# A change to a kernel

A Trainium2 kernel in raw Bass. Each change is traced through the code before it is run; then its result is given, and at the end why.

## The inputs

From the reference program:

~~~python
kernel_name = 'mk_xattn_seq_d4_seqx_r8_913f70'
~~~

The reference program's inputs, by name, type and shape:

~~~text
x: float32 [4, 512, 128]
ctx_2048: float32 [4, 77, 256]
mask_S_fk1: float32 [512]
mask_S_fk0: float32 [512]
L0_xattn_Wq: float32 [128, 1024]
L0_xattn_Wk: float32 [256, 1024]
L0_xattn_Wv: float32 [256, 1024]
L0_xattn_Wo: float32 [1024, 128]
L0_xattn_bo: float32 [128]
L0_xattn_token_indices_A: int32 [2]
L0_xattn_token_indices_B: int32 [2]
L1_xattn_wq: float32 [128, 128]
L1_xattn_wk: float32 [256, 32]
L1_xattn_wv: float32 [256, 32]
L1_xattn_wo: float32 [128, 128]
L1_xattn_norm_w: float32 [128]
L2_xattn_Wq: float32 [128, 1024]
L2_xattn_Wk: float32 [256, 1024]
L2_xattn_Wv: float32 [256, 1024]
L2_xattn_Wo: float32 [1024, 128]
L2_xattn_bo: float32 [128]
L2_xattn_token_indices_A: int32 [2]
L2_xattn_token_indices_B: int32 [2]
L3_xattn_Wq: float32 [128, 1024]
L3_xattn_Wk: float32 [256, 1024]
L3_xattn_Wv: float32 [256, 1024]
L3_xattn_Wo: float32 [1024, 128]
L3_xattn_bo: float32 [128]
L3_xattn_token_indices_A: int32 [2]
L3_xattn_token_indices_B: int32 [2]
~~~

## The kernel

This version passes the check below. Lines that stand in the diff are not repeated here, as marked.

~~~python
from contextlib import ExitStack
import concourse.bass as bass
from concourse import mybir
F32 = mybir.dt.float32
F32R = mybir.dt.float32r
I32 = mybir.dt.int32
ALU = mybir.AluOpType
ACT = mybir.ActivationFunctionType
AX = mybir.AxisListType
LAYERS = 4
BATCH, SEQ, C = 4, 512, 128
KEYS, CTX = 77, 256
HEADS, HDIM = 16, 64
INNER = HEADS * HDIM
P = 128
TILES = BATCH * SEQ // P
TPB = SEQ // P
HK = HEADS * KEYS
BK = BATCH * KEYS
CHUNKS = [(c * P, min(P, HK - c * P)) for c in range((HK + P - 1) // P)]
QUADS = [CHUNKS[0:4], CHUNKS[4:8], CHUNKS[8:10]]
NQ = len(QUADS)
HPB = 4
HALF = 2 * HPB
OUT_PARTS = [(0, 3), (3, 6), (6, 8), (8, 10)]
KC = CTX // P
PAIRS = INNER // P
# ... lines 28 to 73 stand in the diff
        xT_hi = sb("xT_hi", [P, BATCH, SEQ], F32R)
        xT_lo = sb("xT_lo", [P, BATCH, SEQ], F32R)
        ones = sb("ones", [P, 1])
# ... lines 77 to 83 stand in the diff
        wq_sb = sb("wq_sb", [P, INNER])
        wk_sb = sb("wk_sb", [P, KC, INNER])
        wv_sb = sb("wv_sb", [P, KC, INNER])
        wo_sb = sb("wo_sb", [P, PAIRS, C])
        wqT = sb("wqT", [P, PAIRS, C])
        m_hi = sb("m_hi", [P, BATCH, HEADS, KEYS], F32R)
        m_lo = sb("m_lo", [P, BATCH, HEADS, KEYS], F32R)
        vwT = sb("vwT", [P, BATCH, HEADS, KEYS])
        kT = vwT[:, 0:2].rearrange("p b h k -> p (b h k)").rearrange("p (c n) -> p c n", n=BK)
        vw = sb("vw", [P, BATCH, len(CHUNKS), C])
        vT = vw[:, 0:2].rearrange("p b c n -> p (b c n)")[:, 0:PAIRS * BK].rearrange("p (c n) -> p c n", n=BK)
        prob = sb("prob", [P, RING, HK])
        mx = sb("mx", [P, RING, HEADS])
        tot = sb("tot", [P, RING, HEADS])
        rec = sb("rec", [P, RING, HEADS])
        pT = sb("pT", [P, 2, len(CHUNKS), SEQ])
        used = [0]
        def scratch(*shape):
            size = 1
            for n in shape:
                size *= n
            at = used[0]
            used[0] += size
            flat = pT[0:KEYS, 1].rearrange("p c n -> p (c n)")[:, at:at + size]
            if len(shape) == 1:
# ... lines 109 to 120 stand in the diff
        in_b = scratch(LAYERS)
        not_b = scratch(LAYERS)
        in_a = scratch(LAYERS)
        marked = scratch(LAYERS)
# ... lines 125 to 137 stand in the diff
        s_ready = sem("s_ready")
        s_marked = sem("s_marked")
        s_cum_mm = sem("s_cum_mm")
        s_order = sem("s_order")
        s_ind_mm = sem("s_ind_mm")
# ... lines 143 to 149 stand in the diff
        s_wqs = sem("s_wqs")
        s_wqT_mm, s_wqT_act, s_wqT_dve = sem("s_wqT_mm"), sem("s_wqT_act"), sem("s_wqT_dve")
        s_ctx_mm, s_ctx_act, s_ctx_dve = sem("s_ctx_mm"), sem("s_ctx_act"), sem("s_ctx_dve")
# ... lines 153 to 166 stand in the diff
        out_dram = out.rearrange("b (t p) c -> p (b t) c", p=P)
        block = stack.enter_context(nc.Block())
        def by_head(ap):
            return ap.rearrange("p (h k) -> p h k", k=KEYS)
        def by_batch(bank):
            return bank[:, 0:BK].rearrange("p (b k) -> p b k", k=KEYS)
        def half_banks(h):
            return ps[:, 2 * h:2 * h + 2, 0:HPB * KEYS].rearrange("p a (h k) -> p a h k", k=KEYS)
        def walk(schedule, l, does):
            for step, n, later in schedule:
                if step in does:
                    does[step](l + later, n)
        def run(engine, does):
            walk(FIRST, -1, does)
            with engine.Fori(0, LAYERS - 1) as l:
                walk(LAYER, l, does)
            walk(LAST, LAYERS - 1, does)
        def first(l):
# ... lines 185 to 218 stand in the diff
                             start=True, stop=True).then_inc(s_cum_mm, 1)
            pe.wait_ge(s_order, 1)
            for l in range(LAYERS):
                for side in range(2):
                    at = (2 * l + side) * MARKED
                    mm = nc.tensor.matmul(ps[:, 5, at:at + MARKED], sides[:, l, side], order[:, l, 0:MARKED],
                                          start=True, stop=True)
            mm.then_inc(s_ind_mm, 1)
# ... lines 227 to 251 stand in the diff
                    pe.wait_ge(s_wqT_dve, l + 1)
                else:
                    pe.wait_ge(s_k, l * PAIRS + c)
                for kc in range(KC):
# ... lines 256 to 262 stand in the diff
                                          start=(kc == 0), stop=(kc == KC - 1))
                mm.then_inc(s_v_mm, 1)
            def m(l, c):
                pe.wait_ge(s_k, l * PAIRS + (c + 1))
                for h in (2 * c, 2 * c + 1):
                    r = HDIM * (h % 2)
                    if h >= 2:
                        pe.wait_ge(s_mlo, l * HEADS + (h - 1))
                    nc.tensor.matmul(ps[:, 2 + h % 2, 0:BK], wqT[r:r + HDIM, c], kT[r:r + HDIM, c],
# ... lines 272 to 285 stand in the diff
                for t in range(TILES):
                    mm = nc.tensor.matmul(ps[:, OUT_BANK, t:t + 1], xsq[:, t // TPB, (t % TPB) * P:(t % TPB + 1) * P],
                                          ones[:], start=True, stop=True)
# ... lines 289 to 304 stand in the diff
                if t == 0:
                    pe.wait_ge(s_mlo, l * HEADS + HEADS)
                    pe.wait_ge(s_v, l * PAIRS + PAIRS)
                if j == 0:
                    pe.wait_ge(s_xlo, l * BATCH + (b + 1))
                hi, lo = xT_hi[:, b, j * P:(j + 1) * P], xT_lo[:, b, j * P:(j + 1) * P]
                for half in range(2):
                    if t >= 1:
                        pe.wait_ge(s_shift, l * (2 * TILES) + (2 * t + half - 1))
                    for i in range(2):
                        n, h0 = 2 * half + i, HALF * half + HPB * i
                        bank = ps[:, n, 0:HPB * KEYS]
                        cols_hi = m_hi[:, b, h0:h0 + HPB].rearrange("p h k -> p (h k)")
                        cols_lo = m_lo[:, b, h0:h0 + HPB].rearrange("p h k -> p (h k)")
                        nc.tensor.matmul(bank, hi, cols_hi, start=True, stop=False)
                        nc.tensor.matmul(bank, hi, cols_lo, start=False, stop=False)
                        mm = nc.tensor.matmul(bank, lo, cols_hi, start=False, stop=True)
# ... lines 322 to 337 stand in the diff
                if part % TPB == 0:
                    pe.wait_ge(s_pT, l * (NQ * TILES) + NQ * TPB * (b + 1))
# ... lines 340 to 346 stand in the diff
                                          start=(c == 0), stop=(c == len(CHUNKS) - 1))
                if part % TPB == TPB - 1:
                    mm.then_inc(s_out, 1)
            def final(l, b):
# ... lines 351 to 374 stand in the diff
                nc.scalar.copy(wqT[:, 0:4].rearrange("p c n -> p (c n)"), ps[:, 0]).then_inc(s_wqT_act, 1)
                act.wait_ge(s_ctx_mm, l * 2 + 1)
                nc.scalar.copy(ctxT[:, 0], ps[:, 2, 0:BK]).then_inc(s_ctx_act, 1)
            def kv(l, c):
                act.wait_ge(s_k_mm, l * PAIRS + (c + 1))
                nc.scalar.copy(kT[:, c], ps[:, 0, 0:BK]).then_inc(s_k, 1)
            def m(l, c):
                for h in (2 * c, 2 * c + 1):
# ... lines 383 to 396 stand in the diff
                act.wait_ge(s_shift, l * (2 * TILES) + 2 * (t + 1))
                nc.scalar.activation(prob[:, t % RING], prob[:, t % RING], ACT.Exp, scale=inv[:, t:t + 1]
                                     ).then_inc(s_exp, 1)
            def keep_pT(l, t):
                b, j = t // TPB, t % TPB
                if j == 0 and b >= 2:
                    act.wait_ge(s_out, l * BATCH + (b - 1))
                if t == 0 and not first(l):
                    act.wait_ge(s_out, l * BATCH)
                for q in range(NQ):
                    n = NQ * t + q
                    act.wait_ge(s_pT_mm, l * (NQ * TILES) + (n + 1))
                    copy_quad(nc.scalar.copy, pT[:, b % 2, :, j * P:(j + 1) * P], q, ps[:, TURN_BANK + q]
                              ).then_inc(s_pT, 1)
            def final(l, b):
                if b % 2 == 0:
                    act.wait_ge(s_fin_mm, b + 1)
# ... lines 414 to 421 stand in the diff
            def chain(ins):
# ... lines 423 to 429 stand in the diff
            chain(last)
            chain(nc.vector.tensor_tensor(hit[:, 0], hit[:, 0], hit[:, 1], ALU.max))
            nc.vector.tensor_tensor(in_b, hit[:, 0, :, 2], hit[:, 0, :, 3], ALU.max)
            chain(nc.vector.tensor_tensor(in_a, hit[:, 0, :, 0], hit[:, 0, :, 1], ALU.max))
            chain(nc.vector.tensor_scalar(not_b, in_b, -1.0, 1.0, ALU.mult, ALU.add))
            chain(nc.vector.tensor_tensor(in_a, in_a, not_b, ALU.mult))
            nc.vector.tensor_tensor(marked, in_a, in_b, ALU.add).then_inc(s_marked, 1)
            dve.wait_ge(s_marked, 1)
            chain(nc.vector.tensor_scalar(plain, marked, -1.0, 1.0, ALU.mult, ALU.add))
            nc.vector.tensor_copy(sides[:, :, 0], in_a.unsqueeze(2).to_broadcast([KEYS, LAYERS, P]))
            nc.vector.tensor_copy(sides[:, :, 1], in_b.unsqueeze(2).to_broadcast([KEYS, LAYERS, P]))
            dve.wait_ge(s_cum_mm, 1)
            nc.vector.tensor_tensor(slot[:, 0], ps[0:KEYS, 4, 0:LAYERS], marked, ALU.mult)
            chain(nc.vector.scalar_tensor_tensor(slot[:, 1], ps[0:KEYS, 4, LAYERS:2 * LAYERS], key_sb[:, 0:1], plain,
                                                 ALU.add, ALU.mult))
            chain(nc.vector.tensor_tensor(slot[:, 2], slot[:, 0], slot[:, 1], ALU.add))
# ... lines 446 to 456 stand in the diff
            dve.wait_ge(s_ind, 1)
            def token_bias(l):
                wide = [P, TPB, MARKED]
                for side, to in ((0, bias_a), (1, bias)):
                    last = nc.vector.tensor_tensor(to[:], side_bias[:, side].unsqueeze(2).to_broadcast(wide),
                                                   in_place[:, bass.ds(l, 1), side].to_broadcast(wide), ALU.mult)
                last.then_inc(s_bias, 1)
# ... lines 464 to 470 stand in the diff
                nc.vector.tensor_copy(wqT[:, 4:8].rearrange("p c n -> p (c n)"), ps[:, 1]).then_inc(s_wqT_dve, 1)
                dve.wait_ge(s_ctx_mm, l * 2 + 2)
                nc.vector.tensor_copy(ctxT[:, 1], ps[:, 3, 0:BK]).then_inc(s_ctx_dve, 1)
            def kv(l, c):
                dve.wait_ge(s_v_mm, l * PAIRS + (c + 1))
                nc.vector.tensor_copy(vT[:, c], ps[:, 1, 0:BK]).then_inc(s_v, 1)
            def m(l, c):
                for h in (2 * c, 2 * c + 1):
# ... lines 479 to 511 stand in the diff
                if t >= RING:
                    dve.wait_ge(s_pT_mm, l * (NQ * TILES) + NQ * (t - RING + 1))
                for half in range(2):
# ... lines 515 to 553 stand in the diff
            def normalise(l, t):
                pool.wait_ge(s_rec, l * TILES + (t + 1))
# ... lines 556 to 562 stand in the diff
    for c in range(4 * q + len(full), min(4 * q + 4, len(CHUNKS))):
        rows, at = CHUNKS[c][1], (c - 4 * q) * P
        last = copy(dst[0:rows, c], bank[0:rows, at:at + P])
    return last
def lay_out(inputs):
    import numpy as np
    def heads64(w, axis):
        shape = list(w.shape)
        shape[axis:axis + 1] = [HEADS, HDIM]
        full = np.zeros(shape, w.dtype)
        small = list(w.shape)
        small[axis:axis + 1] = [HEADS, w.shape[axis] // HEADS]
        at = [slice(None)] * len(shape)
        at[axis + 1] = slice(0, w.shape[axis] // HEADS)
        full[tuple(at)] = w.reshape(small)
        shape = list(w.shape)
        shape[axis] = INNER
        return full.reshape(shape)
    def repeated(w):
        kv = 4
        d = w.shape[1] // kv
        return np.repeat(w.reshape(w.shape[0], kv, d), HEADS // kv, axis=1).reshape(w.shape[0], HEADS * d)
    big = ("L0_xattn_", "L2_xattn_", "L3_xattn_")
    a = {k: np.asarray(v) for k, v in inputs.items()}
    def stack(name, one):
        return np.stack([a[big[0] + name], one, a[big[1] + name], a[big[2] + name]])
    d = {"x": a["x"], "ctx": a["ctx_2048"]}
    d["wq"] = stack("Wq", heads64(a["L1_xattn_wq"], 1))
    d["wk"] = stack("Wk", heads64(repeated(a["L1_xattn_wk"]), 1))
    d["wv"] = stack("Wv", heads64(repeated(a["L1_xattn_wv"]), 1))
    d["wo"] = stack("Wo", heads64(a["L1_xattn_wo"], 0))
    zeros, ones = np.zeros((C,), np.float32), np.ones((C,), np.float32)
    plain, normed = (HDIM ** -0.5, 0.0, 1.0), (8 ** -0.5, 1.0 / C, 1e-5)
    small = np.zeros((P, LAYERS, 5), np.float32)
# ... lines 597 to 614 stand in the diff
    import concourse.bacc as bacc
    from concourse.bass_utils import run_bass_kernel_spmd
    nc = bacc.Bacc("TRN2", target_bir_lowering=False, num_devices=1)
    arrays, aps = {}, {}
    for name, value in lay_out(inputs).items():
        value = np.ascontiguousarray(value)
        arrays[f"in_{name}"] = value
        aps[name] = nc.dram_tensor(f"in_{name}", value.shape, mybir.dt.from_np(value.dtype), kind="ExternalInput").ap()
    out = nc.dram_tensor("out_x", (BATCH, SEQ, C), F32, kind="ExternalOutput").ap()
    build(nc, out=out, **aps)
    result = run_bass_kernel_spmd(nc, [arrays], core_ids=[0])
    return result.results[0]["out_x"]
~~~

## The check

Each version is built for the chip and then run in the instruction-level simulator with its race detector on. The run must end, and the outputs must be finite and agree with the reference within bounds. A version can fail by a data race, a semaphore race, a deadlock, NaN or inf, wrong values, a read of memory that it has not written, or a refusal by the build. The simulator fills memory that was never written with NaN and refuses most reads of bytes that still belong to an earlier tile. The race detector takes semaphore waits and drains, with what follows from them, as order. Queue order serves between TensorE's matmuls and transposes, except in the row-tile case below; on another engine it does not order a compute instruction's write after an earlier compute instruction's read, whatever the distance. It also counts as data races, when nothing orders them, two engines on one PSUM bank and 32-partition quadrant, reads included; two matmuls from different row tiles of one tiling mode into one bank and quadrant; and two Pool instructions in which different Q7 cores both read or both write the same 16 partitions, the cores being counted from each operand's start partition. A wait on an engine's compute instruction covers its earlier compute instructions. Most reads of SBUF or PSUM bytes last written under another tensor's name are refused, padding included.

## Change 1, to the kernel above

~~~diff
--- before.py
+++ after.py
@@ -28,46 +28,53 @@
 SUPPRESS = 20.0
 RING = 4
 MARKED = 4
-N_WDMA = 7
-N_CONST = 9
 NORM_W, SCALE, MEAN, EPS, BO = range(5)
 TURN_BANK, OUT_BANK = 4, 7
-def tile_step(s):
-    steps = [("residual", s // TPB - 2)] if s >= 8 and s % TPB == 0 else []
-    steps += [("scores", s + 3)] if s + 3 < TILES else []
-    steps += [("softmax", s + 2)] if s + 2 < TILES else []
-    steps += [("output", s - TPB)] if s >= TPB else []
-    steps += [("turn", s)]
-    steps += [("split", s // TPB - 2)] if s >= 8 and s % TPB == 1 else []
-    return steps
 def now(*steps):
     return [(step, n, 0) for step, n in steps]
 def ahead(*steps):
     return [(step, n, 1) for step, n in steps]
-REST = ahead(("norm", 0), ("scores", 0), ("w", 0), ("w", 1), ("w", 2), ("scores", 1), ("w", 3), ("w", 4), ("softmax", 0),
-             ("w", 5), ("w", 6), ("scores", 2), ("w", 7), ("vw", 0), ("softmax", 1), ("vw", 1), ("vw", 2), ("vw", 3))
-FIRST = (ahead(("scale", 0), ("turn_w", 0), ("kv", 0), ("kv", 1))
-         + [x for c in range(PAIRS) for x in (ahead(("kv", c + 1)) if 1 <= c < PAIRS - 1 else []) + ahead(("m", c))]
+def tile_step(s, *beside):
+    steps = [("scores", s + 3)] if s + 3 < TILES else []
+    steps += [("normalise", s + 1)] if 0 <= s + 1 < TILES else []
+    steps += [("shift", s + 3)] if s + 3 < TILES else []
+    steps += [("exp", s + 2)] if 0 <= s + 2 < TILES else []
+    steps += [("residual", s // TPB - 2)] if s >= 8 and s % TPB == 0 else []
+    steps += list(beside)
+    steps += [("turn", s)] if s >= 0 else []
+    steps += [("output", s - TPB)] if s >= TPB else []
+    steps += [("split", s // TPB - 2)] if s >= 8 and s % TPB == 1 else []
+    return steps
+REST = ahead(*tile_step(-3, ("norm", 0), ("w", 0), ("w", 1)), *tile_step(-2, ("w", 2), ("w", 3), ("w", 4)),
+             *tile_step(-1, ("w", 5), ("w", 6), ("w", 7)))
+FIRST = (ahead(("scale", 0), ("turn_w", 0), ("kv", 0), ("kv", 1), ("m", 0))
+         + [x for c in range(1, PAIRS)
+            for x in (ahead(("kv", c + 1)) if c < PAIRS - 1 else []) + ahead(("m", c))
+            + (ahead(("turn_x", c - 3)) if 3 <= c < 3 + BATCH else [])]
          + REST)
+TILE_STEPS = [x for s in range(13) for x in tile_step(s, *([("vw", s)] if s < BATCH else []))]
 LAYER = (
-    [x for s in range(13) for x in now(*tile_step(s)) + (ahead(("scale", 0)) if s == 10 else [])]
-    + now(("output", 9)) + ahead(("turn_w", 0)) + now(("softmax", 15), ("turn", 13), ("split", 1)) + ahead(("kv", 0))
-    + now(("output", 10), ("turn", 14)) + ahead(("kv", 1)) + now(("output", 11), ("turn", 15))
-    + ahead(("m", 0), ("kv", 2)) + now(("residual", 2), ("output", 12)) + ahead(("m", 1), ("kv", 3))
+    now(*TILE_STEPS) + ahead(("scale", 0)) + now(*tile_step(13)) + ahead(("turn_w", 0))
+    + now(*tile_step(14)) + ahead(("kv", 0)) + now(*tile_step(15)) + ahead(("kv", 1))
+    + now(("residual", 2)) + ahead(("m", 0), ("kv", 2)) + now(("output", 12)) + ahead(("m", 1), ("kv", 3))
     + now(("split", 2), ("output", 13)) + ahead(("m", 2), ("kv", 4)) + now(("output", 14))
     + ahead(("m", 3), ("kv", 5)) + now(("output", 15)) + ahead(("m", 4), ("kv", 6))
-    + now(("residual", 3), ("split", 3)) + ahead(("m", 5), ("kv", 7), ("m", 6), ("m", 7)) + REST)
-LAST = [x for s in range(TILES) for x in now(*tile_step(s)) if x[0] != "split"] + now(
-    ("residual", 2), ("output", 12), ("output", 13), ("final", 0), ("output", 14), ("final", 1),
-    ("output", 15), ("final", 2), ("residual", 3), ("final", 3))
-def build(nc, x, ctx, wq, wk, wv, wo, small, idx, masks, ident, key, keys, before, upto, out):
+    + now(("residual", 3)) + ahead(("m", 5), ("kv", 7)) + now(("split", 3)) + ahead(("m", 6), ("m", 7)) + REST)
+LAST = now(*[x for x in TILE_STEPS if x[0] != "split"]) + now(
+    *[x for s in (13, 14, 15) for x in tile_step(s) if x[0] != "split"],
+    ("residual", 2), ("final", 0), ("output", 12), ("output", 13), ("final", 1), ("output", 14), ("final", 2),
+    ("output", 15), ("residual", 3), ("final", 3))
+def build(nc, x, ctx, wq, wk, wv, wo, vectors, idx, ranks, out):
     with ExitStack() as stack:
         def sb(name, shape, dt=F32):
             return stack.enter_context(nc.sbuf_tensor(name, shape, dt))
         def sem(name):
             return stack.enter_context(nc.semaphore(name))
         ps = stack.enter_context(nc.psum_tensor("ps", [P, 8, 512], F32))
-        ident_sb = sb("ident_sb", [P, P])
+        vectors_sb = sb("vectors_sb", [P, P + 5 * LAYERS + 2 * TPB])
+        ident_sb = vectors_sb[:, 0:P]
+        small_sb = vectors_sb[:, P:P + 5 * LAYERS].rearrange("p (l n) -> p l n", n=5)
+        mask_sb = vectors_sb[:, P + 5 * LAYERS:].rearrange("p (s j) -> p s j", j=TPB)
         x_sb = sb("x_sb", [P, TILES, C])
         xsq = x_sb[:].rearrange("p (b j) c -> p b (j c)", b=BATCH)
         xT = sb("xT", [P, BATCH, SEQ])
@@ -77,7 +84,7 @@
         halfs = sb("halfs", [P, TILES])
         msum = sb("msum", [P, TILES])
         inv = sb("inv", [P, TILES])
-        small_sb = sb("small_sb", [P, LAYERS, 5])
+        bo_now = sb("bo_now", [P, 1])
         rowscale = sb("rowscale", [P, LAYERS])
         ctx_sb = sb("ctx_sb", [KEYS, BATCH, CTX])
         ctxT = sb("ctxT", [P, KC, BK])
@@ -109,12 +116,15 @@
                 return flat
             names = "abc"[:len(shape)]
             return flat.rearrange(f"p ({' '.join(names)}) -> p {' '.join(names)}", **dict(zip(names, shape)))
-        mask_sb = sb("mask_sb", [P, 2, TPB])
         side_bias = sb("side_bias", [P, 2, TPB])
         in_place = sb("in_place", [P, LAYERS, 2, MARKED])
         bias_a = sb("bias_a", [P, TPB, MARKED])
         bias = sb("bias", [P, TPB, MARKED])
-        key_sb = scratch(2)
+        ranks_sb = scratch(2 + 3 * KEYS)
+        key_sb = ranks_sb[:, 0:2]
+        keys_sb = ranks_sb[:, 2:2 + KEYS]
+        before_sb = ranks_sb[:, 2 + KEYS:2 + 2 * KEYS]
+        upto_sb = ranks_sb[:, 2 + 2 * KEYS:]
         idx_sb = sb("idx_sb", [KEYS, LAYERS, 4], I32)
         idx_f = scratch(LAYERS, 4)
         hit = scratch(2, LAYERS, 4)
@@ -125,13 +135,12 @@
         plain = scratch(LAYERS)
         slot = scratch(3, LAYERS)
         sides = scratch(LAYERS, 2, P)
-        keys_sb = scratch(KEYS)
-        before_sb = scratch(KEYS)
-        upto_sb = scratch(KEYS)
         order = sb("order", [KEYS, LAYERS, KEYS])
+        s_idx = sem("s_idx")
         s_const = sem("s_const")
+        s_ctx = sem("s_ctx")
         s_x = sem("s_x")
-        s_weights = sem("s_weights")
+        s_wq, s_wk, s_wv, s_wo = sem("s_wq"), sem("s_wk"), sem("s_wv"), sem("s_wo")
         s_stored = sem("s_stored")
         s_half = sem("s_half")
         s_setup = sem("s_setup")
@@ -143,7 +152,7 @@
         s_ind = sem("s_ind")
         s_bias = sem("s_bias")
         s_biased = sem("s_biased")
-        s_xT_mm, s_xT_act, s_xT_dve = sem("s_xT_mm"), sem("s_xT_act"), sem("s_xT_dve")
+        s_xT_mm, s_xT_act = sem("s_xT_mm"), sem("s_xT_act")
         s_xhi, s_xlo = sem("s_xhi"), sem("s_xlo")
         s_xsq = sem("s_xsq")
         s_norm_mm, s_msum, s_inv = sem("s_norm_mm"), sem("s_msum"), sem("s_inv")
@@ -153,14 +162,16 @@
         s_k_mm, s_k = sem("s_k_mm"), sem("s_k")
         s_v_mm, s_v = sem("s_v_mm"), sem("s_v")
         s_m_mm, s_mhi, s_mlo = sem("s_m_mm"), sem("s_mhi"), sem("s_mlo")
-        s_w_mm, s_w_act, s_w_dve = sem("s_w_mm"), sem("s_w_act"), sem("s_w_dve")
-        s_vw_mm, s_vw_act, s_vw_dve = sem("s_vw_mm"), sem("s_vw_act"), sem("s_vw_dve")
+        s_w_mm, s_w = sem("s_w_mm"), sem("s_w")
+        s_vw_mm, s_vw = sem("s_vw_mm"), sem("s_vw")
         s_scores = sem("s_scores")
         s_max = sem("s_max")
         s_shift = sem("s_shift")
         s_exp, s_sum, s_rec, s_prob = sem("s_exp"), sem("s_sum"), sem("s_rec"), sem("s_prob")
         s_pT_mm, s_pT = sem("s_pT_mm"), sem("s_pT")
         s_out = sem("s_out")
+        s_bo = sem("s_bo")
+        s_biased_out = sem("s_biased_out")
         s_resid = sem("s_resid")
         s_fin_mm, s_fin = sem("s_fin_mm"), sem("s_fin")
         x_dram = x.rearrange("b (t p) c -> p (b t) c", p=P)
@@ -185,34 +196,23 @@
             return isinstance(l, int) and l == 0
         @block.sync
         def _(sp):
-            for b in range(BATCH):
-                sp.dma_start(x_sb[:, TPB * b:TPB * (b + 1)], x_dram[:, TPB * b:TPB * (b + 1)]).then_inc(s_x, 16)
             for l in range(LAYERS):
                 if l >= 1:
-                    sp.wait_ge(s_wqs, l)
+                    sp.wait_ge(s_wqT_mm, 2 * l)
                     sp.wait_ge(s_w_mm, l * HEADS)
-                sp.dma_start(wq_sb[:], wq[l]).then_inc(s_weights, 16)
-                wk_l = wk[l].rearrange("(k p) n -> p k n", p=P)
-                wv_l = wv[l].rearrange("(k p) n -> p k n", p=P)
-                sp.dma_start(wk_sb[:, 0], wk_l[:, 0]).then_inc(s_weights, 16)
-                sp.dma_start(wk_sb[:, 1], wk_l[:, 1]).then_inc(s_weights, 16)
-                sp.dma_start(wv_sb[:, 0], wv_l[:, 0]).then_inc(s_weights, 16)
-                sp.dma_start(wv_sb[:, 1], wv_l[:, 1]).then_inc(s_weights, 16)
-                wo_l = wo[l].rearrange("(c p) n -> p c n", p=P)
-                sp.dma_start(wo_sb[:, 0:4], wo_l[:, 0:4]).then_inc(s_weights, 16)
-                sp.dma_start(wo_sb[:, 4:8], wo_l[:, 4:8]).then_inc(s_weights, 16)
+                sp.dma_start(wq_sb[:], wq[l]).then_inc(s_wq, 16)
+                sp.dma_start(wk_sb[:], wk[l].rearrange("(k p) n -> p k n", p=P)).then_inc(s_wk, 16)
+                sp.dma_start(wv_sb[:], wv[l].rearrange("(k p) n -> p k n", p=P)).then_inc(s_wv, 16)
+                if l == 0:
+                    sp.dma_start(x_sb[:], x_dram).then_inc(s_x, 16)
+                sp.dma_start(wo_sb[:], wo[l].rearrange("(c p) n -> p c n", p=P)).then_inc(s_wo, 16)
             for b in range(BATCH):
                 sp.wait_ge(s_fin, b + 1)
                 sp.dma_start(out_dram[:, TPB * b:TPB * (b + 1)], x_sb[:, TPB * b:TPB * (b + 1)]).then_inc(s_stored, 16)
             sp.wait_ge(s_stored, 16 * BATCH)
         @block.tensor
         def _(pe):
-            pe.wait_ge(s_const, 16 * N_CONST)
-            pe.wait_ge(s_x, 16 * BATCH)
-            for b in range(BATCH):
-                for j in range(TPB):
-                    mm = nc.tensor.transpose(ps[:, b, j * P:(j + 1) * P], x_sb[:, TPB * b + j], ident_sb[:])
-                mm.then_inc(s_xT_mm, 1)
+            pe.wait_ge(s_idx, 32)
             pe.wait_ge(s_marked, 1)
             nc.tensor.matmul(ps[0:KEYS, 4, 0:LAYERS], before_sb, marked, start=True, stop=True)
             nc.tensor.matmul(ps[0:KEYS, 4, LAYERS:2 * LAYERS], upto_sb, marked,
@@ -227,25 +227,33 @@
             def turn_w(l, _):
                 pe.wait_ge(s_wqs, l + 1)
                 if first(l):
-                    pe.wait_ge(s_xT_act, 2)
-                    pe.wait_ge(s_xT_dve, 2)
+                    pe.wait_ge(s_const, 16)
                 else:
                     pe.wait_ge(s_shift, l * (2 * TILES) - 1)
                 for half in range(2):
                     for i in range(4):
                         c = 4 * half + i
-                        mm = nc.tensor.transpose(ps[:, half, i * P:(i + 1) * P], wq_sb[:, c * P:(c + 1) * P], ident_sb[:])
+                        mm = nc.tensor.transpose(ps[:, half, i * P:(i + 1) * P], wq_sb[:, c * P:(c + 1) * P], ident_sb)
                     mm.then_inc(s_wqT_mm, 1)
-                if not first(l):
+                if first(l):
+                    pe.wait_ge(s_ctx, 16)
+                else:
                     pe.wait_ge(s_shift, l * (2 * TILES))
                 for kc in range(KC):
                     for b in range(BATCH):
                         mm = nc.tensor.matmul(ps[:, 2 + kc, b * KEYS:(b + 1) * KEYS], ctx_sb[:, b, kc * P:(kc + 1) * P],
                                               order[:, l], start=True, stop=True)
                     mm.then_inc(s_ctx_mm, 1)
+            def turn_x(_, b):
+                if b == 0:
+                    pe.wait_ge(s_x, 16)
+                    pe.wait_ge(s_ind, 1)
+                for j in range(TPB):
+                    mm = nc.tensor.transpose(ps[:, 4 + b, j * P:(j + 1) * P], x_sb[:, TPB * b + j], ident_sb)
+                mm.then_inc(s_xT_mm, 1)
             def kv(l, c):
                 if c == 0:
-                    pe.wait_ge(s_weights, (l + 1) * (16 * N_WDMA))
+                    pe.wait_ge(s_wk, (l + 1) * 16)
                     pe.wait_ge(s_ctx_act, l + 1)
                     pe.wait_ge(s_ctx_dve, l + 1)
                     pe.wait_ge(s_wqT_act, l + 1)
@@ -256,7 +264,9 @@
                     mm = nc.tensor.matmul(ps[:, 0, 0:BK], wk_sb[:, kc, c * P:(c + 1) * P], ctxT[:, kc],
                                           start=(kc == 0), stop=(kc == KC - 1))
                 mm.then_inc(s_k_mm, 1)
-                if c >= 1:
+                if c == 0:
+                    pe.wait_ge(s_wv, (l + 1) * 16)
+                else:
                     pe.wait_ge(s_v, l * PAIRS + c)
                 for kc in range(KC):
                     mm = nc.tensor.matmul(ps[:, 1, 0:BK], wv_sb[:, kc, c * P:(c + 1) * P], ctxT[:, kc],
@@ -272,14 +282,15 @@
                                      start=True, stop=True).then_inc(s_m_mm, 1)
             def w(l, c):
                 if c == 0:
+                    pe.wait_ge(s_wo, (l + 1) * 16)
                     pe.wait_ge(s_v, l * PAIRS + PAIRS)
+                    if first(l):
+                        pe.wait_ge(s_xT_act, 4)
                 for h in (2 * c, 2 * c + 1):
                     r = HDIM * (h % 2)
-                    if h >= 2:
-                        pe.wait_ge(s_w_act if h % 2 else s_w_dve, l * PAIRS + c)
-                    if first(l) and h < 2:
-                        pe.wait_ge(s_ind, 1)
-                    nc.tensor.matmul(ps[:, 4 + h % 2, 0:BK], wo_sb[r:r + HDIM, c], vT[r:r + HDIM, c],
+                    if h >= 3:
+                        pe.wait_ge(s_w, l * HEADS + (h - 2))
+                    nc.tensor.matmul(ps[:, TURN_BANK + h % 3, 0:BK], wo_sb[r:r + HDIM, c], vT[r:r + HDIM, c],
                                      start=True, stop=True).then_inc(s_w_mm, 1)
             def norm(l, _):
                 pe.wait_ge(s_xsq, (l + 1) * BATCH)
@@ -289,16 +300,14 @@
                 mm.then_inc(s_norm_mm, 1)
             def vw_turn(l, b):
                 if b == 0:
-                    pe.wait_ge(s_w_act, l * PAIRS + PAIRS)
-                    pe.wait_ge(s_w_dve, l * PAIRS + PAIRS)
+                    pe.wait_ge(s_w, l * HEADS + HEADS)
                 flat = vwT[:, b].rearrange("p h k -> p (h k)")
                 for q, quad in enumerate(QUADS):
-                    f = NQ * b + q
-                    if f >= 3:
-                        pe.wait_ge(s_vw_act if f % 2 else s_vw_dve, l * 6 + (f - 1) // 2)
+                    if b >= 1:
+                        pe.wait_ge(s_pT, l * (NQ * TILES) + (NQ * (b - 1) + q + 1))
                     for i, (at, n) in enumerate(quad):
-                        mm = nc.tensor.transpose(ps[0:n, TURN_BANK + f % 3, i * P:(i + 1) * P], flat[:, at:at + n],
-                                                 ident_sb[:])
+                        mm = nc.tensor.transpose(ps[0:n, TURN_BANK + q, i * P:(i + 1) * P], flat[:, at:at + n],
+                                                 ident_sb)
                     mm.then_inc(s_vw_mm, 1)
             def scores(l, t):
                 b, j = t // TPB, t % TPB
@@ -322,16 +331,15 @@
                     mm.then_inc(s_scores, 1)
             def turn(l, t):
                 pe.wait_ge(s_prob, l * TILES + (t + 1))
-                if t == 0:
-                    pe.wait_ge(s_vw_act, l * 6 + 6)
-                    pe.wait_ge(s_vw_dve, l * 6 + 6)
                 for q, quad in enumerate(QUADS):
                     n = NQ * t + q
-                    if t >= 1:
+                    if t < BATCH:
+                        pe.wait_ge(s_vw, l * (NQ * BATCH) + (n + 1))
+                    else:
                         pe.wait_ge(s_pT, l * (NQ * TILES) + (n - 2))
                     for i, (at, rows) in enumerate(quad):
                         mm = nc.tensor.transpose(ps[0:rows, TURN_BANK + q, i * P:(i + 1) * P],
-                                                 prob[:, t % RING, at:at + rows], ident_sb[:])
+                                                 prob[:, t % RING, at:at + rows], ident_sb)
                     mm.then_inc(s_pT_mm, 1)
             def output(l, part):
                 b = part // TPB
@@ -340,7 +348,7 @@
                     if b == 0:
                         pe.wait_ge(s_msum, l + 1)
                     else:
-                        pe.wait_ge(s_resid, l * BATCH + b)
+                        pe.wait_ge(s_biased_out, l * BATCH + b)
                 for c in range(*OUT_PARTS[part % TPB]):
                     rows = CHUNKS[c][1]
                     mm = nc.tensor.matmul(ps[:, OUT_BANK], vw[0:rows, b, c], pT[0:rows, b % 2, c],
@@ -351,24 +359,27 @@
                 pe.wait_ge(s_resid, LAYERS * BATCH - BATCH + b + 1)
                 pe.wait_ge(s_shift, LAYERS * 2 * TILES)
                 for j in range(TPB):
-                    mm = nc.tensor.transpose(ps[:, b, j * P:(j + 1) * P], xT[:, b, j * P:(j + 1) * P], ident_sb[:])
+                    mm = nc.tensor.transpose(ps[:, b, j * P:(j + 1) * P], xT[:, b, j * P:(j + 1) * P], ident_sb)
                 mm.then_inc(s_fin_mm, 1)
-            run(pe, {"turn_w": turn_w, "kv": kv, "m": m, "w": w, "norm": norm, "vw": vw_turn,
+            run(pe, {"turn_x": turn_x, "turn_w": turn_w, "kv": kv, "m": m, "w": w, "norm": norm, "vw": vw_turn,
                      "scores": scores, "turn": turn, "output": output, "final": final})
         @block.scalar
         def _(act):
-            for dst, src in ((idx_sb[:], idx), (key_sb, key), (keys_sb, keys), (ident_sb[:], ident),
-                             (small_sb[:], small), (before_sb, before), (upto_sb, upto),
-                             (ctx_sb[:], ctx.rearrange("b k d -> k b d")), (mask_sb[:], masks)):
-                act.dma_start(dst, src).then_inc(s_const, 16)
-            for b in (0, 2):
+            act.dma_start(idx_sb[:], idx).then_inc(s_idx, 16)
+            act.dma_start(ranks_sb, ranks).then_inc(s_idx, 16)
+            act.dma_start(ctx_sb[:], ctx.rearrange("b k d -> k b d")).then_inc(s_ctx, 16)
+            act.dma_start(vectors_sb[:], vectors).then_inc(s_const, 16)
+            def turn_x(_, b):
                 act.wait_ge(s_xT_mm, b + 1)
-                nc.scalar.copy(xT[:, b], ps[:, b]).then_inc(s_xT_act, 1)
+                nc.scalar.copy(xT[:, b], ps[:, 4 + b]).then_inc(s_xT_act, 1)
+                act.wait_ge(s_xT_act, b + 1)
+                nc.scalar.copy(xT_hi[:, b], xT[:, b]).then_inc(s_xhi, 1)
+            def biased_output(l, b):
+                act.wait_ge(s_bo, l + 1)
+                act.wait_ge(s_out, l * BATCH + (b + 1))
+                nc.scalar.activation(xsq[:, b], ps[:, OUT_BANK], ACT.Identity, bias=bo_now[:]).then_inc(s_biased_out, 1)
             def split(l, b):
                 act.wait_ge(s_resid, l * BATCH + (b + 1))
-                nc.scalar.copy(xT_hi[:, b], xT[:, b]).then_inc(s_xhi, 1)
-            for b in range(BATCH):
-                act.wait_ge(s_xT_dve if b % 2 else s_xT_act, b // 2 + 1)
                 nc.scalar.copy(xT_hi[:, b], xT[:, b]).then_inc(s_xhi, 1)
             def turn_w(l, _):
                 act.wait_ge(s_wqT_mm, l * 2 + 1)
@@ -383,14 +394,13 @@
                     act.wait_ge(s_m_mm, l * HEADS + (h + 1))
                     nc.scalar.copy(m_hi[:, :, h], by_batch(ps[:, 2 + h % 2])).then_inc(s_mhi, 1)
             def w(l, c):
-                h = 2 * c + 1
-                act.wait_ge(s_w_mm, l * HEADS + (h + 1))
-                nc.scalar.copy(vwT[:, :, h], by_batch(ps[:, 5])).then_inc(s_w_act, 1)
+                for h in (2 * c, 2 * c + 1):
+                    act.wait_ge(s_w_mm, l * HEADS + (h + 1))
+                    nc.scalar.copy(vwT[:, :, h], by_batch(ps[:, TURN_BANK + h % 3])).then_inc(s_w, 1)
             def keep_vw(l, b):
-                for f in range(NQ * b, NQ * b + NQ):
-                    if f % 2 == 0:
-                        act.wait_ge(s_vw_mm, l * (NQ * BATCH) + (f + 1))
-                        copy_quad(nc.scalar.copy, vw[:, b], f % NQ, ps[:, TURN_BANK + f % 3]).then_inc(s_vw_act, 1)
+                for q in range(NQ):
+                    act.wait_ge(s_vw_mm, l * (NQ * BATCH) + (NQ * b + q + 1))
+                    copy_quad(nc.scalar.copy, vw[:, b], q, ps[:, TURN_BANK + q]).then_inc(s_vw, 1)
             def exp(l, t):
                 if t == 0:
                     act.wait_ge(s_inv, l + 1)
@@ -414,8 +424,8 @@
                     if b:
                         act.wait_ge(s_fin, b)
                     nc.scalar.copy(x_sb[:, TPB * b:TPB * (b + 1)].rearrange("p t c -> p (t c)"), ps[:, b]).then_inc(s_fin, 1)
-            run(act, {"turn_w": turn_w, "kv": kv, "m": m, "w": w, "vw": keep_vw, "softmax": exp, "turn": keep_pT,
-                      "split": split, "final": final})
+            run(act, {"turn_x": turn_x, "turn_w": turn_w, "kv": kv, "m": m, "w": w, "vw": keep_vw, "exp": exp,
+                      "turn": keep_pT, "residual": biased_output, "split": split, "final": final})
         @block.vector
         def _(dve):
             done = [0]
@@ -423,7 +433,7 @@
                 done[0] += 1
                 ins.then_inc(s_setup, 1)
                 dve.wait_ge(s_setup, done[0])
-            dve.wait_ge(s_const, 16 * N_CONST)
+            dve.wait_ge(s_idx, 32)
             chain(nc.vector.tensor_copy(idx_f, idx_sb[:]))
             for w in range(2):
                 last = nc.vector.tensor_scalar(hit[:, w], idx_f, key_sb[:, w:w + 1], None, ALU.is_equal)
@@ -446,11 +456,9 @@
             for l in range(LAYERS):
                 last = nc.vector.tensor_scalar(order[:, l], keys_sb, slot[:, 2, l:l + 1], None, ALU.is_equal)
             last.then_inc(s_order, 1)
+            dve.wait_ge(s_const, 16)
             nc.vector.tensor_tensor(rowscale[:], small_sb[:, :, NORM_W], small_sb[:, :, SCALE], ALU.mult).then_inc(s_ready, 1)
-            for b in (1, 3):
-                dve.wait_ge(s_xT_mm, b + 1)
-                nc.vector.tensor_copy(xT[:, b], ps[:, b]).then_inc(s_xT_dve, 1)
-            chain(nc.vector.tensor_scalar(side_bias[:], mask_sb[:], 1.0, SUPPRESS, ALU.subtract, ALU.mult))
+            chain(nc.vector.tensor_scalar(side_bias[:], mask_sb, 1.0, SUPPRESS, ALU.subtract, ALU.mult))
             dve.wait_ge(s_ind_mm, 1)
             nc.vector.tensor_copy(in_place[:].rearrange("p l s j -> p (l s j)"), ps[:, 5, 0:LAYERS * 2 * MARKED]
                                   ).then_inc(s_ind, 1)
@@ -464,7 +472,9 @@
                 dve.wait_ge(s_bias, l * 2 + 1)
                 nc.vector.tensor_tensor(bias[:], bias[:], bias_a[:], ALU.add).then_inc(s_bias, 1)
             def scale_wq(l, _):
-                dve.wait_ge(s_weights, (l + 1) * (16 * N_WDMA))
+                dve.wait_ge(s_wq, (l + 1) * 16)
+                if first(l):
+                    dve.wait_ge(s_ready, 1)
                 nc.vector.tensor_scalar(wq_sb[:], wq_sb[:], rowscale[:, bass.ds(l, 1)], None, ALU.mult).then_inc(s_wqs, 1)
             def turn_w(l, _):
                 dve.wait_ge(s_wqT_mm, l * 2 + 2)
@@ -479,33 +489,24 @@
                     dve.wait_ge(s_mhi, l * HEADS + (h + 1))
                     nc.vector.tensor_tensor(m_lo[:, :, h], by_batch(ps[:, 2 + h % 2]), m_hi[:, :, h].bitcast(F32),
                                             ALU.subtract).then_inc(s_mlo, 1)
-            def w(l, c):
-                h = 2 * c
-                dve.wait_ge(s_w_mm, l * HEADS + (h + 1))
-                nc.vector.tensor_copy(vwT[:, :, h], by_batch(ps[:, 4])).then_inc(s_w_dve, 1)
             def norm(l, _):
                 dve.wait_ge(s_norm_mm, l + 1)
                 nc.vector.tensor_scalar(msum[:], ps[:, OUT_BANK, 0:TILES], small_sb[:, bass.ds(l, 1), MEAN],
                                         small_sb[:, bass.ds(l, 1), EPS], ALU.mult, ALU.add).then_inc(s_msum, 1)
+                nc.vector.tensor_copy(bo_now[:], small_sb[:, bass.ds(l, 1), BO]).then_inc(s_bo, 1)
                 token_bias(l)
-            def keep_vw(l, b):
-                for f in range(NQ * b, NQ * b + NQ):
-                    if f % 2:
-                        dve.wait_ge(s_vw_mm, l * (NQ * BATCH) + (f + 1))
-                        copy_quad(nc.vector.tensor_copy, vw[:, b], f % NQ, ps[:, TURN_BANK + f % 3]).then_inc(s_vw_dve, 1)
-            def shift(l, t):
-                at = l * (2 * TILES) + 2 * t
-                wide = [P, 2, HPB]
-                own_max = [mx[:, t % RING, HALF * half:HALF * (half + 1)].rearrange("p (a h) -> p a h", a=2)
-                           for half in range(2)]
+            def add_bias(l, t):
                 if t == 0:
                     dve.wait_ge(s_bias, l * 2 + 2)
                 for half in range(2):
-                    dve.wait_ge(s_scores, at + (half + 1))
+                    dve.wait_ge(s_scores, l * (2 * TILES) + (2 * t + half + 1))
                     places = half_banks(half)[:, :, :, 0:MARKED]
-                    nc.vector.tensor_tensor(places, places,
-                                            bias[:, t % TPB].unsqueeze(1).unsqueeze(1).to_broadcast(wide + [MARKED]),
-                                            ALU.add).then_inc(s_biased, 1)
+                    nc.vector.tensor_tensor(places, places, bias[:, t % TPB].unsqueeze(1).unsqueeze(1).to_broadcast(
+                        [P, 2, HPB, MARKED]), ALU.add).then_inc(s_biased, 1)
+            def shift(l, t):
+                at = l * (2 * TILES) + 2 * t
+                own_max = [mx[:, t % RING, HALF * half:HALF * (half + 1)].rearrange("p (a h) -> p a h", a=2)
+                           for half in range(2)]
                 for half in range(2):
                     dve.wait_ge(s_biased, at + (half + 1))
                     nc.vector.tensor_reduce(own_max[half], half_banks(half), AX.X, ALU.max).then_inc(s_max, 1)
@@ -515,39 +516,39 @@
                     dve.wait_ge(s_max, at + (half + 1))
                     to = prob[:, t % RING, HALF * KEYS * half:HALF * KEYS * (half + 1)]
                     nc.vector.tensor_tensor(to.rearrange("p (a h k) -> p a h k", a=2, k=KEYS), half_banks(half),
-                                            own_max[half].unsqueeze(3).to_broadcast(wide + [KEYS]),
+                                            own_max[half].unsqueeze(3).to_broadcast([P, 2, HPB, KEYS]),
                                             ALU.subtract).then_inc(s_shift, 1)
             def denominators(l, t):
                 dve.wait_ge(s_exp, l * TILES + (t + 1))
                 nc.vector.tensor_reduce(tot[:, t % RING], by_head(prob[:, t % RING]), AX.X, ALU.add).then_inc(s_sum, 1)
+            def reciprocals(l, t):
                 dve.wait_ge(s_sum, l * TILES + (t + 1))
                 nc.vector.reciprocal(rec[:, t % RING], tot[:, t % RING]).then_inc(s_rec, 1)
-            def residual(l, b):
-                dve.wait_ge(s_out, l * BATCH + (b + 1))
-                nc.vector.scalar_tensor_tensor(xT[:, b], ps[:, OUT_BANK], small_sb[:, bass.ds(l, 1), BO], xT[:, b],
-                                               ALU.add, ALU.add).then_inc(s_resid, 1)
             def final(l, b):
                 if b % 2:
                     dve.wait_ge(s_fin_mm, b + 1)
                     dve.wait_ge(s_fin, b)
                     nc.vector.tensor_copy(x_sb[:, TPB * b:TPB * (b + 1)].rearrange("p t c -> p (t c)"), ps[:, b]
                                           ).then_inc(s_fin, 1)
-            run(dve, {"scale": scale_wq, "turn_w": turn_w, "kv": kv, "m": m, "w": w, "norm": norm, "vw": keep_vw, "scores": shift,
-                      "softmax": denominators, "residual": residual, "final": final})
+            run(dve, {"scale": scale_wq, "turn_w": turn_w, "kv": kv, "m": m, "norm": norm, "scores": add_bias,
+                      "shift": shift, "exp": denominators, "normalise": reciprocals, "final": final})
         @block.gpsimd
         def _(pool):
             nc.gpsimd.memset(ones[:], 1.0)
             nc.gpsimd.memset(halfs[:], -0.5).then_inc(s_half, 1)
             pool.wait_ge(s_half, 1)
-            def halve_and_square(b):
+            def turn_x(_, b):
+                pool.wait_ge(s_xhi, b + 1)
                 nc.gpsimd.tensor_tensor(xT_lo[:, b], xT[:, b], xT_hi[:, b].bitcast(F32), ALU.subtract).then_inc(s_xlo, 1)
                 nc.gpsimd.tensor_tensor(xsq[:, b], xT[:, b], xT[:, b], ALU.mult).then_inc(s_xsq, 1)
-            for b in range(BATCH):
-                pool.wait_ge(s_xhi, b + 1)
-                halve_and_square(b)
+            def residual(l, b):
+                pool.wait_ge(s_biased_out, l * BATCH + (b + 1))
+                nc.gpsimd.tensor_tensor(xT[:, b], xT[:, b], xsq[:, b], ALU.add).then_inc(s_resid, 1)
             def split(l, b):
+                pool.wait_ge(s_resid, l * BATCH + (b + 1))
+                nc.gpsimd.tensor_tensor(xsq[:, b], xT[:, b], xT[:, b], ALU.mult).then_inc(s_xsq, 1)
                 pool.wait_ge(s_xhi, (l + 1) * BATCH + (b + 1))
-                halve_and_square(b)
+                nc.gpsimd.tensor_tensor(xT_lo[:, b], xT[:, b], xT_hi[:, b].bitcast(F32), ALU.subtract).then_inc(s_xlo, 1)
             def norm(l, _):
                 pool.wait_ge(s_msum, l + 1)
                 nc.gpsimd.tensor_tensor(inv[:], msum[:], halfs[:], ALU.pow).then_inc(s_inv, 1)
@@ -556,7 +557,7 @@
                 nc.gpsimd.tensor_tensor(by_head(prob[:, t % RING]), by_head(prob[:, t % RING]),
                                         rec[:, t % RING].unsqueeze(2).to_broadcast([P, HEADS, KEYS]),
                                         ALU.mult).then_inc(s_prob, 1)
-            run(pool, {"softmax": normalise, "split": split, "norm": norm})
+            run(pool, {"turn_x": turn_x, "normalise": normalise, "residual": residual, "split": split, "norm": norm})
 def copy_quad(copy, dst, q, bank):
     full = [c for c in range(4 * q, min(4 * q + 4, len(CHUNKS))) if CHUNKS[c][1] == P]
     last = copy(dst[:, full[0]:full[-1] + 1], bank[:, 0:len(full) * P].rearrange("p (c n) -> p c n", n=P))
@@ -597,18 +598,15 @@
     small[:, :, NORM_W] = np.stack([ones, a["L1_xattn_norm_w"], ones, ones], axis=1)
     small[:, :, SCALE:EPS + 1] = np.array([plain, normed, plain, plain], np.float32)
     small[:, :, BO] = stack("bo", zeros).T
-    d["small"] = small
     none = np.full((2,), -1000, np.int32)
     rows = [np.concatenate([a[name + "token_indices_A"], a[name + "token_indices_B"]] if name else [none, none])
             for name in ("L0_xattn_", None, "L2_xattn_", "L3_xattn_")]
     d["idx"] = np.broadcast_to(np.stack(rows), (KEYS, LAYERS, 4))
-    d["masks"] = np.stack([a["mask_S_fk1"], a["mask_S_fk0"]]).reshape(2, TPB, P).transpose(2, 0, 1)
-    d["ident"] = np.eye(P, dtype=np.float32)
+    masks = np.stack([a["mask_S_fk1"], a["mask_S_fk0"]]).reshape(2, TPB, P).transpose(2, 0, 1)
+    d["vectors"] = np.concatenate([np.eye(P, dtype=np.float32), small.reshape(P, -1), masks.reshape(P, -1)], axis=1)
     at = np.arange(KEYS, dtype=np.float32)
-    d["key"] = np.stack([at, at - KEYS], axis=1)
-    d["keys"] = np.broadcast_to(at, (KEYS, KEYS))
-    d["before"] = (at[:, None] < at[None, :]).astype(np.float32)
-    d["upto"] = (at[:, None] >= at[None, :]).astype(np.float32)
+    d["ranks"] = np.concatenate([np.stack([at, at - KEYS], axis=1), np.broadcast_to(at, (KEYS, KEYS)),
+                                 (at[:, None] < at[None, :]), (at[:, None] >= at[None, :])], axis=1).astype(np.float32)
     return d
 def kernel(**inputs):
     import numpy as np
~~~

### Trace

1. Hunks in order.
   - Schedule: N_WDMA and N_CONST go. `tile_step`, `REST`, `FIRST`, `LAYER` and `LAST` are rewritten, with new steps `normalise`, `shift`, `exp` and `turn_x`.
   - Tensors: `vectors_sb` [128, 156] holds identity, small and masks. `bo_now` [128, 1] is new. `ranks_sb` is scratch of 233 columns.
   - Semaphores: `s_idx`, `s_ctx`, `s_wq`, `s_wk`, `s_wv`, `s_wo`, `s_w`, `s_vw`, `s_bo`, `s_biased_out` are new.
   - SP: one DMA per weight, and x in one DMA.
   - PE: `turn_x` into banks 4 to 7, `w` and `vw` turning over banks 4 to 6, `final` unchanged but for the identity.
   - ACT: takes all `w` and `vw` copies, `turn_x`, and `biased_output` into `xsq`.
   - DVE: `shift` is split into `add_bias` and `shift`, `denominators` into two steps, and `norm` also copies `bo_now`.
   - Pool: `turn_x`, `residual` and a reordered `split`.
   - Host layout: concatenated `vectors` and `ranks`.

2. Packed inputs. Width 128 + 5·4 + 2·4 = 156 matches the concatenation of eye (128), small (20) and masks (8). For ranks, 2 + 3·77 = 233 columns, in the order key, keys, before, upto on both sides. The scratch total is unchanged, since 2 + 77·3 was held before as separate pieces.

3. Are setup reads covered by the new waits? DVE waits `s_idx` 32, the full count of two DMAs, before `idx_sb` and `key_sb`. PE waits 32 before `before_sb`. The Trainium skill warns that intermediate DMA counts say nothing about which bytes have landed; only the full total is used here. `small_sb` and `mask_sb` are read after `dve.wait_ge(s_const, 16)`, the identity after PE's `pe.wait_ge(s_const, 16)`, and `ctx_sb` after `pe.wait_ge(s_ctx, 16)`. `rowscale` is read after `dve.wait_ge(s_ready, 1)`. All closed.

4. Weight reloads: can layer 1's DMA overtake layer 0's reads? `wq_sb` is read by the transposes, closed by `sp.wait_ge(s_wqT_mm, 2 * l)`. For wk, wv and wo, `sp.wait_ge(s_w_mm, l * HEADS)` covers the PE's last `w` matmul and everything PE did before it, `kv` included.

5. `turn_x` into banks 4 to 7. Bank 4 was read by DVE for `slot` and bank 5 for `in_place`. `pe.wait_ge(s_ind, 1)` stands on that later DVE copy and covers both reads. ACT copies bank 4 + b after `s_xT_mm` b + 1, then waits `s_xT_act` b + 1 before reading `xT[:, b]` again. Pool waits `s_xhi` b + 1 before squaring into `xsq[:, b]`, which aliases `x_sb`; the PE's read of that batch was finished before ACT's copy. `w` in the first layer waits `s_xT_act` 4 before reusing banks 4 to 6. These are ordered.

6. First pass through the schedule up to REST, `l + later = 0`. DVE runs `scale` (`s_wq` 16, `s_ready` 1), `turn_w`, then `kv` and `m` for c = 0 to 7. PE gates `turn_w` on `s_wqs` 1, and `kv` at c = 0 on `s_wk`, `s_wv` and the four context and wqT copies. `m` waits `s_k` and, from h = 2, `s_mlo`. Banks 0 and 1 serve `kv`, banks 2 and 3 serve `m`; each waits for its copy. No stall appears here, and no unordered pair.

7. Now REST. `tile_step(-3, ("norm", 0), ("w", 0), ("w", 1))` with s = -3:
   - `s + 3 < TILES` gives `("scores", 0)`.
   - `0 <= s + 1` is 0 <= -2, false, so no `normalise`.
   - `s + 3 < TILES` gives `("shift", 0)`.
   - `0 <= s + 2` is 0 <= -1, false, so no `exp`.
   - No residual; then `list(beside)`: `("norm", 0)`, `("w", 0)`, `("w", 1)`.
   - `turn` needs s >= 0; none.

   REST therefore begins `scores 0, shift 0, norm 0, w 0, w 1`. The removed REST began with `("norm", 0), ("scores", 0)`.

8. Does anything on DVE depend on that order? DVE maps `"scores": add_bias`, `"shift": shift` and `"norm": norm`, and `walk` emits them in schedule order. `add_bias(0, 0)` opens with `if t == 0: dve.wait_ge(s_bias, l * 2 + 2)`, which is `s_bias >= 2`. Who raises `s_bias`? Only `token_bias`: `last.then_inc(s_bias, 1)` and, after `dve.wait_ge(s_bias, l * 2 + 1)`, the add into `bias` with `.then_inc(s_bias, 1)`. Its definition precedes any call, and its one call is the last line of DVE's `norm`.

   So at l = 0, `s_bias` is 0 when DVE reaches the wait for 2, and the two increments lie behind that wait in DVE's own stream.

9. Could another engine or an unseen line raise `s_bias`? The DVE program after setup is fully covered by the diff and the printed pieces; `token_bias(l)` appears once. The semaphore serves DVE's bias tiles, written by no other engine in the printed code. The wait is an instruction in DVE's stream, and the Trainium skill describes the VectorE queue as strict FIFO, so `norm`'s instructions cannot pass it. The stall is closed on itself.

10. What follows on the others: PE finishes scores 0 (it needs `s_mlo` 16, `s_v` 8 and `s_xlo` 1, all available) and norm, then the `w` matmuls that ACT's copies feed. `scores 1` needs `s_shift` 1, which DVE never posts. Pool waits for `s_msum` 1 in `norm`, also DVE's. ACT's `exp 0` waits for `s_inv` 1, which Pool raises. SP first waits for `s_wqT_mm` 2 and `s_w_mm` 16 before layer 1's weights. Nothing can finish.

11. Remaining places, briefly. `biased_output` writes `xsq[:, b]` after `s_bo` l + 1, which follows DVE's wait on `s_norm_mm`, so the PE's norm read of `xsq` is done. Bank 7 is handed back through `s_biased_out`. `w` over three banks waits `s_w` h - 2, freeing the bank used three heads earlier. `vw` and `turn` share banks 4 to 6: a `vw` at b >= 1 waits for `s_pT` of the previous tile's same quad, and `turn` at t < 4 waits for `s_vw`. In LAST, `final 2` follows `residual 2`, whose `s_resid` Pool posts. None of these shows a fault, and the steps after REST are not reached.

12. Weighing. The only fault found is the DVE self-wait of step 8. It holds on every schedule, at the first REST, before any output. No race was found in the setup, `kv`, `m` or `turn_x` work that runs ahead of it. The forecast is that the run never ends: DVE waits for `s_bias` 2 while the instructions that raise it stand behind in its own queue.

Verdict before the run: it deadlocks (chance of passing: 3 in 100).

### Result

The version deadlocked.

~~~text
DeadlockException: Deadlock detected!
simulate(): machine quiescent with 42 timeline(s) still parked — deadlock:
  core 0 I-1944: parked on SemWait { wait: SyncWait { sync_type: semaphore, id: 126, ant_name: Some("s_inv"), wait_mode: sem_ge_imm, wait_value: Some(1), wait_reg: None }, receive_overhead_ns: 4 }
  core 0 I-267: parked on SemWait { wait: SyncWait { sync_type: semaphore, id: 147, ant_name: Some("s_shift"), wait_mode: sem_ge_imm, wait_value: Some(1), wait_reg: None }, receive_overhead_ns: 29 }
  core 0 I-2773: parked on SemWait { wait: SyncWait { sync_type: semaphore, id: 117, ant_name: Some("s_bias"), wait_mode: sem_ge_imm, wait_value: Some(2), wait_reg: None }, receive_overhead_ns: 11 }
~~~

## Trying a fix

Step 8 found this: the wait for `s_bias` 2 is DVE's in `add_bias`. Step 10 gives `s_shift` 1 to PE's `scores` 1 and `s_inv` 1 to ACT's `exp` 0. `REST` must place `norm` before `scores` 0; both `FIRST` and `LAYER` use it.

~~~diff
--- before.py
+++ after.py
@@ -46,5 +46,5 @@
     steps += [("split", s // TPB - 2)] if s >= 8 and s % TPB == 1 else []
     return steps
-REST = ahead(*tile_step(-3, ("norm", 0), ("w", 0), ("w", 1)), *tile_step(-2, ("w", 2), ("w", 3), ("w", 4)),
+REST = ahead(("norm", 0), *tile_step(-3, ("w", 0), ("w", 1)), *tile_step(-2, ("w", 2), ("w", 3), ("w", 4)),
              *tile_step(-1, ("w", 5), ("w", 6), ("w", 7)))
 FIRST = (ahead(("scale", 0), ("turn_w", 0), ("kv", 0), ("kv", 1), ("m", 0))
~~~

With `norm` first, DVE raises `s_bias` to 2 before `add_bias` waits for it. PE's `norm` needs only `s_xsq`, which Pool raises in `turn_x` or `split`, both earlier in the schedule, so no new cycle arises. Bank 7 is already copied out by then. No count or space changes. The remaining risk is a race in the tile steps that the deadlock kept from running; the printed waits there appear to close. Chance of passing: 87 in 100.

The patched version passed the check.

The run confirms that one moved entry clears the deadlock and that no race, second stall or wrong value shows behind it in the check; the patched version was not run on a chip. It cures the fault. It gives up `scores 0` ahead of `norm 0`: PE's scores 0 now also stands behind the wait for all four batches of `s_xsq`. `REST` serves `FIRST` and `LAYER`, so no other place needs mending.

## Why change 1 failed

The rule is from the code: an engine must not wait for a count that the semaphore can reach only through instructions behind that wait in the engine's own stream. Before change 1, `REST` began `("norm", 0), ("scores", 0)`, so both increments came first. A chip would hang too: the skill's page on hangs lists unsatisfiable semaphore waits as a cause; not run.

The trace in hindsight. The forecast was right. Steps 7 and 8 decided it, and both hold. Step 10's consequences appear in the message: for `scores 1` the wait comes to 2·1 + 0 − 1 = 1 on `s_shift`. The checks closed in steps 3 to 5 and 11 are supported by the patched version, which keeps those lines and passes. It keeps the new steps of the schedule and moves only the entry for `norm 0`.

To carry over. When a schedule table is reordered, look in each engine's stream for waits whose count can be reached only with that engine's own increments, and check that those increments still precede the wait. Include increments buried in a helper called from another step.
